# A change to a kernel

A Trainium2 kernel in raw Bass. Each change is traced through the code before it is run; then its result is given, and at the end why.

## The inputs

The reference program's inputs, by name, type and shape:

~~~text
L0_attn_x: float32 [1, 1024, 256]
L0_attn_Wq: float32 [16, 256, 16]
L0_attn_bq: float32 [16, 16]
L0_attn_Wk: float32 [16, 256, 16]
L0_attn_bk: float32 [16, 16]
L0_attn_Wv: float32 [16, 256, 16]
L0_attn_bv: float32 [16, 16]
L0_attn_Wo: float32 [256, 256]
L0_attn_bo: float32 [256]
L0_ffn_router_w: float32 [32, 256]
L0_ffn_router_b: float32 [32]
L0_ffn_gate_w: float32 [32, 192, 256]
L0_ffn_up_w: float32 [32, 192, 256]
L0_ffn_down_w: float32 [32, 256, 192]
L0_ffn_shared_gate_w: float32 [192, 256]
L0_ffn_shared_up_w: float32 [192, 256]
L0_ffn_shared_down_w: float32 [256, 192]
L1_attn_wq: float32 [256, 256]
L1_attn_wk: float32 [256, 256]
L1_attn_wv: float32 [256, 256]
L1_attn_wo: float32 [256, 256]
L1_ffn_w_norm: float32 [256]
L1_ffn_w_router: float32 [256, 32]
L1_ffn_w_gate: float32 [32, 256, 176]
L1_ffn_w_up: float32 [32, 256, 176]
L1_ffn_w_down: float32 [32, 176, 256]
L1_ffn_sw_gate: float32 [256, 704]
L1_ffn_sw_up: float32 [256, 704]
L1_ffn_sw_down: float32 [704, 256]
L1_ffn_w_shared_gate: float32 [256, 1]
~~~

## The kernel

This version passes the check below. Parts that the changes do not touch are left out, as marked.

~~~python
import numpy as np
import concourse.bass as bass
from concourse import mybir
from contextlib import ExitStack
F32 = mybir.dt.float32
BF16 = mybir.dt.bfloat16
I32 = mybir.dt.int32
U32 = mybir.dt.uint32
ALU = mybir.AluOpType
ACT = mybir.ActivationFunctionType
AX = mybir.AxisListType
P = 128
T = 1024
NT = T // P
D = 256
KD = D // P
H = 16
DH = D // H
HG = 4
NG = H // HG
CH = 512
NC = T // CH
TPC = CH // P
E = 32
K = 4
SCALE = DH ** -0.5
LN_EPS = 1e-5
RMS_EPS = 1e-6
BIG = 1.0e30
SKIP = float(1 << 20)
CAP = 128
PARTS = 3
Q_PARTS = (0, 0, 0, 1, 1, 1, 2)
K_PARTS = (0, 1, 2, 0, 1, 2, 0)
LIST_AFTER = (3, 7)
HM = H // KD
NPROD = 7
KQ = NPROD * DH
NSH = 2
KX = KQ + NSH
GP = HG * DH
INTER = (192, 176)
SHARED = (192, 704)
HALF = P // 2
FULL = 1
SFULL = tuple(w // P for w in SHARED)
UPC = 2 * FULL + 1
EW = KD * UPC * P + D
TILES = (64, 32)
E0 = (0, TILES[0])
NR = (E, E + 1)
RING = 4
ROW_RING = 8
OUT_RING = 4
QUARTERS = 4
QT = NT // QUARTERS
R0 = (0, TILES[0] // ROW_RING)
W0 = (0, TILES[0] // RING)
SLOTS_AT = D
GATES_AT = D + K
W = D + 2 * K
def exp_steps():
    out = [(0, b) for b in range(TPC)]
    for b in range(TPC):
        out += [(1, b), (1, TPC + b)]
    return out
STEPS = exp_steps()
NSTEP = len(STEPS)
def max_units():
    units = []
    for i in range(NT):
        if i >= TPC:
            units += [(0, i, hh, 1, 0, CH) for hh in range(HG)]
        w = (i % TPC + 1) * P
        n = {1: 4, 2: 2, 3: 1, 4: 1}[w // P]
        units += [(1, i, hh, n, (i // TPC) * CH, w) for hh in range(0, HG, n)]
    return units
MAX_UNITS = max_units()
NMAX = len(MAX_UNITS)
CHUNK_UNITS = [sum(u[1] < TPC * (c + 1) for u in MAX_UNITS) for c in range(NC)]
RB = 3
PB = 3
OWN_RATE, NEXT_RATE = 4, (5, 4, 4, 4)
OWN_AHEAD, NEXT_AHEAD = 10, 10
ROWS_AT = (6, NSTEP - 2)
# ... lines 86 to 121 left out
SCHEDULE = schedule()
UNITS = [x for x in SCHEDULE if x[0] in ("max", "rows", "turn")]
UNIT_NO = {x: n for n, x in enumerate(UNITS)}
EMPTIED = [sum(y[0] != "rows" for y in UNITS[:n + 1]) for n in range(len(UNITS))]
ROWS_DONE = [sum(y[0] == "rows" for y in UNITS[:n + 1]) for n in range(len(UNITS))]
DIAGONAL = [b >= TPC * c for c, b in STEPS]
def masked_steps(st):
    g, s = divmod(st, NSTEP)
    return g * sum(DIAGONAL) + sum(DIAGONAL[:s + 1])
NORMS = (("attention0a", TPC), ("attention0b", TPC), ("output0", NT), ("experts0", TPC), ("sum0", NT),
         ("attention1", TPC), ("output1", NT), ("experts1", NT), ("sum1", NT))
SCALED = {name: n + 1 for n, (name, _) in enumerate(NORMS)}
NORMED = {name: sum(t for _, t in NORMS[:n]) for n, (name, _) in enumerate(NORMS)}
DVE_PARTS = ((0, 0), (0, 1))
POOL_PARTS = ((1, 0), (1, 1))
TURNS = tuple(f"{x}{L}" for L in range(2) for x in ("a", "y", "f"))
def turned(tag):
    return KD * TURNS.index(tag)
class Chain:
    def __init__(self, eng, sem):
        self.eng, self.sem, self.n = eng, sem, 0
    def step(self, ins):
        self.n += 1
        ins.then_inc(self.sem, 1)
    def wait(self, back=0):
        self.eng.wait_ge(self.sem, self.n - back)
    def link(self, ins):
        self.step(ins)
        self.wait()
def build(nc, a, out):
    ctx = ExitStack()
    with ctx:
        sems = {}
        def S(name):
            if name not in sems:
                sems[name] = ctx.enter_context(nc.semaphore(name))
            return sems[name]
        def left(L, m, j, part):
            who, those = ("pool", POOL_PARTS) if (m, j) in POOL_PARTS else ("dve", DVE_PARTS)
            return S(f"left{part}_{who}"), len(those) * L + those.index((m, j)) + 1
        def max_rows(eng, L, g, c):
            for j in range(NSH):
                eng.dma_start(QA[KQ + j:KQ + j + 1, HG * g:HG * (g + 1), c * CH:(c + 1) * CH],
                              mT[HG * j:HG * (j + 1), c * CH:(c + 1) * CH]).then_inc(S(f"max_rows{L}_{c}"), 16)
        def take_part(eng, L, m, j, part):
            eng.wait_ge(S(f"parts_p{part}_{L}"), 2 * m + j + 1)
            q = qkf(m, j)
            eng.tensor_tensor(q if part == 1 else by_rows(part_of(m, j, 2)), q, by_rows(part_of(m, j, part - 1)),
                              ALU.subtract)\
               .then_inc(left(L, m, j, part)[0], 1)
        def sb(name, shape, dt=F32):
            return ctx.enter_context(nc.sbuf_tensor(name, shape, dt))
        token_rows = [nc.dram_tensor(f"token_rows{L}", (T, W), F32).ap() for L in range(2)]
        acc = [[nc.dram_tensor(f"acc{L}_{x}", (T + P, D), F32).ap() for x in range(2)] for L in range(2)]
        xres = sb("xres", [P, NT, D])
        xn = sb("xn", [P, NT, W])
        xT = sb("xT", [P, KD, T])
# ... lines 179 to 182 left out
        before = sb("before", [P, P], BF16)
# ... lines 184 to 200 left out
        V = sb("V", [P, NT, H, 32])
# ... lines 202 to 206 left out
        QA = sb("QA", [P, H, T], BF16)
        KA = sb("KA", [P, H, T], BF16)
        X = sb("X", [P, 10240])
        def by_rows(t):
            return t.rearrange("p (c n) -> p c n", n=D)
# ... lines 212 to 215 left out
        def qkf(m, j):
            return xn[:, TPC * j:TPC * (j + 1), 0:D] if m else qk_first[:, j, :, :]
        def part_of(m, j, part):
            return (parts_first[:, j, part, :], (parts_q, parts_k)[j][:, part, :])[m]
# ... lines 220 to 233 left out
        esilu = X[:, 2112:2624].rearrange("p (r n) -> p r n", r=2)
        ssilu = X[:, 3072:4096].rearrange("p (r n) -> p r n", r=2)
        shout = X[:, 4096:6144].rearrange("p (t n) -> p t n", t=NT)
        sum_odd = X[:, 6144:8192].rearrange("p (t n) -> p t n", t=NT)
        onehot = X[:, 8192:9216].rearrange("p (t k e) -> p t k e", t=NT, k=K)
        prod = X[:, 9216:10240].rearrange("p (t k e) -> p t k e", t=NT, k=K)
        w_ex = KAf[:, 0:RING * EW].rearrange("p (r n) -> p r n", r=RING)
# ... lines 241 to 244 left out
        def token_parts(L):
            return Vf[:, 2048:2048 + NT * K * TILES[L]].bitcast(BF16)\
                .rearrange("p (t k a n) -> p t k a n", t=NT, k=K, a=2)
        in_tile = X[:, 9216:10240].bitcast(BF16).rearrange("p (t k n) -> p t k n", t=NT, k=K)
        empty = sb("empty", [P, D])
        own_first = sb("own_first", [P, ROW_RING])
        own = sb("own", [P, ROW_RING])
        mine = sb("mine", [P, RING, K])
        egate = sb("egate", [P, RING])
        token = [sb(f"token{L}", [P, TILES[L]], I32) for L in range(2)]
        token_less = X[:, 2624:2624 + TILES[0]]
        filler = X[:, 2688:2688 + TILES[0]]
        iota_e = sb("iota_e", [P, E])
        iota_t = sb("iota_t", [P, TILES[0]])
        iota_p = sb("iota_p", [P, P], BF16)
        after_end = sb("after_end", [E, TILES[0]], BF16)
# ... lines 261 to 276 left out
        tend = sb("tend", [E, 1])
        dest = sb("dest", [P, NT, E])
        slot = sb("slot", [P, NT, K])
        slot_i = sb("slot_i", [P, NT, K], I32)
        place_i = X[:, 2752:2752 + NT * K].bitcast(I32).rearrange("p (t k) -> p t k", t=NT)
        tile_i = X[:, 2784:2784 + NT * K].bitcast(I32).rearrange("p (t k) -> p t k", t=NT)
        place = X[:, 2816:2816 + NT * K // 2].bitcast(BF16).rearrange("p (t k) -> p t k", t=NT)
        tile_no = X[:, 2848:2848 + NT * K].rearrange("p (t k) -> p t k", t=NT)
        texp_i = sb("texp_i", [1, TILES[0]], I32)
        ps = ctx.enter_context(nc.psum_tensor("ps", [P, 8, CH], F32))
        block = ctx.enter_context(nc.Block())
        @block.sync
        def _(sp):
# ... lines 290 to 293 left out
            def attention_weights(L):
                sp.dma_start(w_qkv[:, :, :, :], a[f"qkv{L}"].rearrange("a (k p) n -> p a k n", p=P))\
                  .then_inc(S(f"w_qkv{L}"), 16)
            def output_weights(L):
                sp.dma_start(w_o[:, :, :], a[f"wo{L}"].rearrange("(k p) n -> p k n", p=P)).then_inc(S(f"w_o{L}"), 16)
            def row_of(dst, name, sem):
                n = dst.shape[1]
                sp.dma_start(dst[:, :], a[name].rearrange("(o n) -> o n", o=1).broadcast_to([P, n])).then_inc(sem, 16)
            def expert_constants(L):
                n, f = (2 * SFULL[L] + 1) * P, SFULL[L]
                sp.dma_start(w_rt[:, :, 0:NR[L]], a[f"router{L}"].rearrange("(k p) n -> p k n", p=P))\
                  .then_inc(S(f"w_router{L}"), 16)
                sp.dma_start(w_sgu[:, :, 0:n], a[f"sgu{L}"]).then_inc(S(f"w_shared{L}"), 16)
                sp.dma_start(w_sdn[:, 0:f, :], a[f"sdn{L}"][0:f * P, :].rearrange("(c p) n -> p c n", p=P))\
                  .then_inc(S(f"w_shared{L}"), 16)
                sp.dma_start(w_sdn[0:SHARED[L] - f * P, f, :], a[f"sdn{L}"][f * P:SHARED[L], :])\
                  .then_inc(S(f"w_shared{L}"), 16)
            def zero_sums(L):
                sp.dma_start(acc[L][0][T:T + P, :], empty[:, 0:D]).then_inc(S(f"acc_start{L}"), 16)
                sp.dma_start(acc[L][1].rearrange("(t p) d -> p t d", p=P),
                             empty[:, 0:D].rearrange("p (o d) -> p o d", o=1).broadcast_to([P, NT + 1, D]))\
                  .then_inc(S(f"acc_start{L}"), 16)
            attention_weights(0)
            sp.dma_start(bias_qk[:, :, :], a["bqk"]).then_inc(S("bias_qkv"), 16)
            row_of(bias_v, "bv", S("bias_qkv"))
            for L in range(2):
# ... lines 320 to 340 left out
                for g in range(NG):
                    for c in range(NC if g else 0):
                        sp.wait_ge(S(f"maxT{L}"), NC * g + c + 1)
                        max_rows(sp, L, g, c)
                        if g == 1 and c == 0:
                            output_weights(L)
                            if L == 0:
# ... lines 348 to 351 left out
                                sp.dma_start(sin_t[:, :], a["sin"]).then_inc(S("rope"), 16)
                                sp.wait_ge(S("empty"), 1)
                        if g == 2 and c == 0:
                            for x in range(2, NG):
                                sp.wait_ge(S(f"qa_rows{L}_{x}"), 16 * 2 * NPROD)
                            expert_constants(L)
                if L == 0:
                    zero_sums(0)
                    zero_sums(1)
                rest = INTER[L] - P
                def weights_in(r, e):
                    sp.dma_start(w_ex[:, r, :], a[f"ex{L}"][bass.ds(e, 1)].rearrange("o p n -> (o p) n"))\
                      .then_inc(S(f"w_ex_{r}"), 16)
                    sp.dma_start(w_rest[0:rest, r, :], a[f"dn{L}"][bass.ds(e, 1)].rearrange("o p n -> (o p) n"))\
                      .then_inc(S(f"w_rest_{r}"), 16)
                def expert_of(i):
                    return i if L == 1 else sp.value_load(texp_i[0:1, bass.ds(i, 1)], min_val=0, max_val=E - 1)
                def rows_out():
                    by_token = token_rows[L].rearrange("(t p) n -> p t n", p=P)
                    if L == 0:
                        sp.wait_ge(S("normed"), NORMED["experts0"] + TPC)
                        sp.wait_ge(S("normed_dve"), TPC)
                    else:
                        sp.wait_ge(S("xn_f1"), NT)
                    sp.dma_start(by_token[:, :, 0:D], xn[:, :, 0:D]).then_inc(S("rows_out"), 16)
                    sp.wait_ge(S(f"slot_no{L}"), 1)
                    sp.dma_start(by_token[:, :, D:W], xn[:, :, D:W]).then_inc(S("rows_out"), 16)
# ... lines 379 to 383 left out
                    weights_in(r, expert_of(r))
                if L == 1:
                    rows_out()
                sp.wait_ge(S(f"sh_sb{L}"), NT)
                sp.dma_start(acc[L][0][0:T, :].rearrange("(t p) d -> p t d", p=P), shout).then_inc(S(f"acc_start{L}"), 16)
                with sp.Fori(RING, TILES[L] - RING + 1, RING) as i0:
                    for r in range(RING):
                        e = expert_of(i0 + r)
                        sp.wait_ge(S("e_down"), E0[L] + i0 + (r - RING + 1))
                        weights_in(r, e)
                for x, dst in enumerate((shout, sum_odd)):
                    sp.wait_ge(S(f"added_{x}"), 16 * (E0[L] + TILES[L]) // 2)
                    for n in range(NC):
                        sp.dma_start(dst[:, n * TPC:(n + 1) * TPC, :],
                                     acc[L][x][n * CH:(n + 1) * CH, :].rearrange("(t p) d -> p t d", p=P))\
                          .then_inc(S(f"sums_in{L}_{n}"), 16)
            for n in range(NC):
                sp.wait_ge(S("final"), TPC * (n + 1))
                sp.dma_start(out.rearrange("(t p) d -> p t d", p=P)[:, n * TPC:(n + 1) * TPC, :],
# ... lines 403 to 405 left out
        def _(pool):
            ch = Chain(pool, S("pool_own"))
            ch.step(pool.memset(empty[:, :], 0.0))
            ch.step(pool.iota(own_first[:, :], pattern=[[P, ROW_RING]], base=0, channel_multiplier=1,
                              allow_small_or_imprecise_dtypes=True))
            for t in (identf, identb, mask_q):
                ch.step(pool.memset(t[:, :], 0.0))
            for t in (before, ones, ones_row):
                ch.step(pool.memset(t[:, :], 1.0))
# ... lines 415 to 422 left out
                              allow_small_or_imprecise_dtypes=True))
            ch.wait()
            pool.memset(empty[:, 0:1], 0.0).then_inc(S("empty"), 1)
            for t in (identf, identb):
                ch.step(pool.affine_select(out=t[:, :], in_=t[:, :], compare_op=ALU.not_equal, fill=1.0,
                                           base=0, pattern=[[-1, P]], channel_multiplier=1))
            ch.step(pool.affine_select(out=mask_q[:, :], in_=mask_q[:, :], compare_op=ALU.is_ge, fill=-BIG,
# ... lines 430 to 435 left out
            ch.wait()
            pool.memset(empty[:, 0:1], 0.0).then_inc(S("consts"), 1)
            pool.wait_ge(S("consts"), 1)
            for L in range(2):
                if L == 1:
                    pool.wait_ge(S("e_down"), TILES[0])
                for m in range(KD):
                    if L == 1:
# ... lines 444 to 460 left out
                for st in range(NG * NSTEP):
# ... lines 462 to 467 left out
                    pool.affine_select(out=block_p, in_=block_p, compare_op=ALU.is_ge, fill=0.0, base=0,
                                       pattern=[[0, HG], [1, P]], channel_multiplier=-1).then_inc(S(f"masked{L}"), 1)
                pool.wait_ge(S(f"attn_proj{L}"), NT)
                ch.link(pool.memset(rows, 0.0))
                def rows_in(i):
                    r = i % ROW_RING
                    if i >= ROW_RING:
                        pool.wait_ge(S("e_tr"), E0[L] + i - ROW_RING + 1)
                        pool.wait_ge(S("e_pick"), E0[L] + i - ROW_RING + 1)
                    pool.indirect_dma_start(
                        out=rows[:, r, :], out_offset=None, in_=token_rows[L],
                        in_offset=bass.IndirectOffsetOnAxis(ap=token[L][:, i:i + 1], axis=0),
                        bounds_check=T - 1, oob_is_err=False).then_inc(S(f"rows_{r}"), 16)
                def add_rows(i):
                    pool.wait_ge(S("e_sb"), E0[L] + i + 1)
                    if i >= 2:
                        pool.wait_ge(S(f"added_{i % 2}"), 16 * (E0[L] // 2 + i // 2))
                    pool.indirect_dma_start(
                        out=acc[L][i % 2], out_offset=bass.IndirectOffsetOnAxis(ap=token[L][:, i:i + 1], axis=0),
                        in_=erows[:, i % OUT_RING, :], in_offset=None,
                        compute_op=ALU.add).then_inc(S(f"added_{i % 2}"), 16)
                pool.wait_ge(S("tokens"), L + 1)
                pool.wait_ge(S("rows_out"), 32 * (L + 1))
                for i in range(ROW_RING):
                    rows_in(i)
                pool.wait_ge(S(f"acc_start{L}"), 16 * 3)
                for i in range(TILES[L]):
                    if i + ROW_RING < TILES[L]:
                        rows_in(i + ROW_RING)
                    add_rows(i)
        @block.tensor
        def _(pe):
            pe.wait_ge(S("consts"), 1)
            def turn_out(tag, n):
                return S("xT_act" if n == 0 else "xT_dve"), turned(tag) + KD
            def transposes(tag, src, ready):
                for n in range(NC):
                    pe.wait_ge(*ready[n])
                    for k in range(KD):
                        for i in range(TPC):
                            mm = pe.transpose(ps[:, KD * n + k, i * P:(i + 1) * P],
                                              src[:, TPC * n + i, k * P:(k + 1) * P], identf[:, :])
                        mm.then_inc(S("turned"), 1)
# ... lines 511 to 642 left out
                def shared_up(u):
                    n, j = divmod(u, nsc)
                    if u >= 2:
                        pe.wait_ge(S(f"s_act{L}"), u - 1)
                    for x in range(2 if j < SFULL[L] else 1):
                        col = (x * SFULL[L] + j if j < SFULL[L] else 2 * SFULL[L]) * P
                        for k in range(KD):
                            mm = pe.matmul(ps[:, 2 * (u % 2) + x, :], w_sgu[:, k, col:col + P],
                                           xT[:, k, n * CH:(n + 1) * CH], start=(k == 0), stop=(k == KD - 1))
                    mm.then_inc(S(f"s_gu{L}"), 1)
# ... lines 653 to 674 left out
                def list_tokens():
                    wide = 2 * TILES[L]
                    parts = token_parts(L)
                    for q in range(QUARTERS):
                        pe.wait_ge(S("token_hi"), NT * L + QT * (q + 1))
                        pe.wait_ge(S("listed"), 2 * QUARTERS * L + 2 * (q + 1))
                        for i in range(QT * q, QT * (q + 1)):
                            for k in range(K):
                                mm = pe.matmul(ps[:, 5, 2 * P:2 * P + wide], at_place[:, i, k, :],
                                               parts[:, i, k, :, :].rearrange("p a n -> p (a n)"),
                                               start=(i == 0 and k == 0), stop=(i == NT - 1 and k == K - 1))
                    mm.then_inc(S("token_ps"), 1)
# ... lines 687 to 700 left out
                def e_transpose(blk, r, first):
                    i = blk * ROW_RING + r
                    pe.wait_ge(S(f"rows_{r}"), 16 * (R0[L] + blk + 1))
                    if not (first and r < 2):
                        pe.wait_ge(S("rowsT"), E0[L] + i - 1)
                    for k in range(KD):
                        mm = pe.transpose(ps[:, r % 2, k * P:(k + 1) * P], rows[:, r, k * P:(k + 1) * P], identf[:, :])
                    mm.then_inc(S("e_tr"), 1)
# ... lines 709 to 721 left out
                def e_down(blk, r, first):
                    i = blk * ROW_RING + r
                    w = r % RING
                    pe.wait_ge(S("e_act"), 2 * (E0[L] + i) + 2)
                    pe.wait_ge(S(f"w_rest_{w}"), 16 * (W0[L] + blk * (ROW_RING // RING) + r // RING + 1))
                    if not (first and r < 2):
                        pe.wait_ge(S("e_sb"), E0[L] + i - 1)
                    pe.matmul(ps[:, 4 + r % 2, 0:D], eact[:, r % 2, 0:P], w_ex[:, w, KD * UPC * P:EW],
                              start=True, stop=False)
                    mm = pe.matmul(ps[:, 4 + r % 2, 0:D], eact[0:erest, r % 2, P:2 * P], w_rest[0:erest, w, :],
                                   start=False, stop=True)
                    mm.then_inc(S("e_down"), 1)
                def e_block(blk, first, last):
                    for r in range(ROW_RING):
                        if not (last and r == ROW_RING - 1):
                            e_transpose(blk + (r + 1) // ROW_RING, (r + 1) % ROW_RING, first and r + 1 < ROW_RING)
                        e_up(blk, r, first)
                        if not (first and r == 0):
                            e_down(blk + (-1 if r == 0 else 0), (r - 1) % ROW_RING, first)
# ... lines 741 to 750 left out
        def _(act):
            for L in range(2):
                def xT_copy(tag):
                    for k in range(KD):
                        act.wait_ge(S("turned"), NC * turned(tag) + k + 1)
                        nc.scalar.activation(xT[:, k, 0:CH], ps[:, k, :], ACT.Copy).then_inc(S("xT_act"), 1)
                def norm(i, dst, src):
                    nc.scalar.activation(dst, src, ACT.Identity, bias=shift[:, i:i + 1], scale=rstd[:, i:i + 1])\
                      .then_inc(S("normed"), 1)
# ... lines 760 to 768 left out
                def qk_out(m):
                    for j in range(2):
                        for n in range(NC):
                            u = (m * 2 + j) * NC + n
                            act.wait_ge(S(f"qk_ps{L}"), u + 1)
                            dst = qkf(m, j)[:, 2 * n:2 * n + 2, :]
                            src = by_rows(ps[:, 4 + u % 4, :])
                            if L == 0:
                                ins = nc.scalar.activation(dst, src, ACT.Identity, bias=bias_qk[:, j, m:m + 1])
                            else:
                                ins = nc.scalar.activation(dst, src, ACT.Copy)
                            ins.then_inc(S(f"qk_sb{L}"), 1)
                def split(m, part):
                    for j in range(2):
                        n = 2 * m + j
                        if part == 0 and L == 0:
                            act.wait_ge(S(f"qk_sb{L}"), (n + 1) * NC)
                        if part == 0 and L == 1:
                            act.wait_ge(S("roped"), n + 1)
                        if part == 1:
                            act.wait_ge(*left(L, m, j, 1))
                        nc.scalar.activation(by_rows(part_of(m, j, part)), qkf(m, j), ACT.Copy)\
                          .then_inc(S(f"parts_p{part + 1}_{L}"), 1)
# ... lines 792 to 807 left out
                def exps(st, p):
                    c, b = STEPS[st % NSTEP]
                    off = max(0, b * P - c * CH)
                    act.wait_ge(S(f"sc{L}"), 2 * st + p + 1)
                    if p == 0 and st >= PB:
                        act.wait_ge(S(f"pv{L}"), st - PB + 1)
                    nc.scalar.activation(probs[:, st % PB, 2 * p:2 * p + 2, off:CH], ps[:, 4 + 2 * p:6 + 2 * p, off:CH],
                                         ACT.Exp, scale=SCALE).then_inc(S(f"exp{L}"), 1)
                def pv_copy(n):
                    g, c = divmod(n, NC)
                    act.wait_ge(S(f"pv{L}"), NSTEP * g + (TPC if c == 0 else NSTEP))
                    if n >= 2:
                        act.wait_ge(S(f"unit{L}"), UNIT_NO[("turn", n - 2)] + 1)
                    nc.scalar.activation(pv_sb[:, n % 2, :], ps[:, RB, :], ACT.Copy).then_inc(S(f"pv_sb{L}"), 1)
                for x in SCHEDULE:
                    if x[0] == "score":
                        exps(*x[1:])
                    elif x[0] == "rows":
# ... lines 826 to 829 left out
                        nc.scalar.activation(mT[:, c * CH:(c + 1) * CH], ps[0:NSH * HG, UNIT_NO[x] % RB, :],
                                             ACT.Copy).then_inc(S(f"maxT{L}"), 1)
                        if g == 0:
                            act.wait_ge(S(f"maxT{L}"), c + 1)
# ... lines 834 to 850 left out
                if L == 1:
                    nc.scalar.activation(gall[:, :, :], gall[:, :, :], ACT.Exp).then_inc(S(f"gate_exp{L}"), 1)
                    nc.scalar.activation(sgate[:, :], lg[:, :, E], ACT.Tanh, scale=0.5).then_inc(S("sgate"), 1)
                parts = token_parts(L)
                for u in range(nsc * NC):
                    if u == 2:
                        if L == 0:
                            act.wait_ge(S("in_tile"), 1)
                        for i in range(NT):
                            nc.scalar.activation(parts[:, i, :, 0, :], (in_tile if L == 0 else onehot)[:, i, :, :],
                                                 ACT.Copy, scale=float(i * P - T)).then_inc(S("token_hi"), 1)
                    act.wait_ge(S(f"s_gu{L}"), u + 1)
                    if u >= 2:
                        act.wait_ge(S(f"s_act{L}"), u - 1)
                    if u % nsc < SFULL[L]:
                        ins = nc.scalar.activation(ssilu[:, u % 2, :], ps[:, 2 * (u % 2), :], ACT.Silu)
                    else:
                        ins = nc.scalar.activation(ssilu[HALF:HALF + srest, u % 2, :], ps[0:srest, 2 * (u % 2), :],
                                                   ACT.Silu)
                    ins.then_inc(S(f"s_silu{L}"), 1)
                if L == 0:
                    for i in range(NT):
                        act.wait_ge(S("sh_down0"), i + 1)
                        nc.scalar.activation(shout[:, i, :], ps[:, 6 + i % 2, 0:D], ACT.Copy).then_inc(S("sh_sb0"), 1)
                def e_tile(blk, r, first):
                    i = blk * RING + r
                    act.wait_ge(S("e_tr"), E0[L] + i + 1)
                    if not (first and r < 2):
                        act.wait_ge(S("e_up"), E0[L] + i - 1)
                    nc.scalar.activation(rowsT[:, r % 2, :, :].rearrange("p k n -> p (k n)"),
                                         ps[:, r % 2, 0:D], ACT.Copy).then_inc(S("rowsT"), 1)
                def e_silu(blk, r, first):
                    i = blk * RING + r
                    act.wait_ge(S("e_up"), E0[L] + i + 1)
                    if not (first and r < 2):
                        act.wait_ge(S("e_act"), 2 * (E0[L] + i - 1))
                    nc.scalar.activation(esilu[:, r % 2, 0:P], ps[:, 2 + r % 2, 0:P], ACT.Silu).then_inc(S("e_silu"), 1)
                    nc.scalar.activation(esilu[HALF:HALF + erest, r % 2, P:2 * P], ps[0:erest, 2 + r % 2, 2 * P:3 * P],
                                         ACT.Silu).then_inc(S("e_silu"), 1)
                def e_block(blk, first, last):
                    for r in range(RING):
                        if not (last and r == RING - 1):
                            e_tile(blk + (r + 1) // RING, (r + 1) % RING, first and r + 1 < RING)
                        e_silu(blk, r, first)
# ... lines 895 to 903 left out
        def _(dve):
# ... lines 905 to 919 left out
            def scales(t0, t1):
                ch.wait()
                for i in range(t0, t1):
                    ch.step(v.bn_aggr(mv[:, i, :], stats[:, i, :]))
                ch.wait()
                inv_sqrt(rstd, mv[:, t0:t1, 1], LN_EPS, t0, t1)
                v.scalar_tensor_tensor(shift[:, t0:t1], mv[:, t0:t1, 0], -1.0, rstd[:, t0:t1], ALU.mult, ALU.mult)\
                 .then_inc(S("scaled"), 1)
# ... lines 928 to 942 left out
            def norm_second_half():
                for i in range(TPC, NT):
                    v.tensor_scalar(xn[:, i, 0:D], xres[:, i, :], mv[:, i, 0:1], rstd[:, i:i + 1],
                                    ALU.subtract, ALU.mult).then_inc(S("normed_dve"), 1)
            def xT_copy(tag):
                for k in range(KD):
                    dve.wait_ge(S("turned"), NC * turned(tag) + KD + k + 1)
                    v.tensor_copy(xT[:, k, CH:T], ps[:, KD + k, :]).then_inc(S("xT_dve"), 1)
            halves = (list(range(0, TPC)), list(range(TPC, NT)))
            for L in range(2):
# ... lines 953 to 1057 left out
                def shared_mult(u):
                    n, j = divmod(u, nsc)
                    dve.wait_ge(S(f"s_silu{L}"), u + 1)
                    if j < SFULL[L]:
                        ins = v.tensor_tensor(actv[:, j, n * CH:(n + 1) * CH], ps[:, 2 * (u % 2) + 1, :],
                                              ssilu[:, u % 2, :], ALU.mult)
                    else:
                        up = slice(HALF, HALF + srest)
                        ins = v.tensor_tensor(actv[0:srest, j, n * CH:(n + 1) * CH], ps[up, 2 * (u % 2), :],
                                              ssilu[up, u % 2, :], ALU.mult)
                    ins.then_inc(S(f"s_act{L}"), 1)
# ... lines 1069 to 1100 left out
                else:
# ... lines 1102 to 1104 left out
                    ins = v.tensor_tensor(dest[:, :, :], dest[:, :, :],
                                          tbeg[:, :].rearrange("p (o e) -> p o e", o=1).broadcast_to([P, NT, E]), ALU.add)
                ins.then_inc(S(f"dest_done{L}"), 1)
                dve.wait_ge(S(f"dest_done{L}"), 1)
                ch.link(v.tensor_tensor(prod[:, :, :, :], onehot[:, :, :, :],
                                        dest[:, :, :].rearrange("p t (o e) -> p t o e", o=1)
                                        .broadcast_to([P, NT, K, E]), ALU.mult))
                ch.link(v.tensor_reduce(slot[:, :, :], prod[:, :, :, :], AX.X, ALU.add))
                v.tensor_copy(xn[:, :, SLOTS_AT:GATES_AT], slot[:, :, :]).then_inc(S(f"slot_no{L}"), 1)
                parts = token_parts(L)
                def token_lo(q):
                    those = slice(QT * q, QT * (q + 1))
                    v.tensor_scalar(parts[:, those, :, 1, :], (in_tile if L == 0 else onehot)[:, those, :, :],
                                    own_first[:, 0:1], None, ALU.mult).then_inc(S("listed"), 1)
                def at_places(q):
                    those = slice(QT * q, QT * (q + 1))
                    v.tensor_tensor(at_place[:, those, :, :],
                                    iota_p[:, :].rearrange("p (a b n) -> p a b n", a=1, b=1).broadcast_to([P, QT, K, P]),
                                    place[:, those, :].rearrange("p t (k o) -> p t k o", o=1)
                                    .broadcast_to([P, QT, K, P]), ALU.is_equal).then_inc(S("listed"), 1)
                def tokens():
                    n = TILES[L]
                    less, fill = token_less[:, 0:n], filler[:, 0:n]
                    dve.wait_ge(S("token_ps"), L + 1)
                    ch.link(v.tensor_copy(fill, ps[:, 5, 2 * P + n:2 * P + 2 * n]))
                    ch.link(v.tensor_tensor(less, ps[:, 5, 2 * P:2 * P + n], fill, ALU.add))
                    ch.link(v.tensor_scalar(fill, less, 0.0, own_first[:, 0:1], ALU.is_equal, ALU.mult))
                    v.scalar_tensor_tensor(token[L][:, :], less, float(T), fill, ALU.add, ALU.add)\
                     .then_inc(S("tokens"), 1)
                if L == 0:
                    dve.wait_ge(S("texp_ps"), 1)
                    v.tensor_scalar(texp_i[:, :], ps[0:1, 5, P:P + TILES[0]], float(E - 1), None, ALU.min)\
                     .then_inc(S("tile_expert"), 1)
                    ch.link(v.tensor_copy(slot_i[:, :, :], slot[:, :, :]))
                    ch.step(v.tensor_scalar(place_i, slot_i[:, :, :], P - 1, None, ALU.bitwise_and))
                    ch.link(v.tensor_scalar(tile_i, slot_i[:, :, :], 7, None, ALU.arith_shift_right))
                    ch.step(v.tensor_copy(place, place_i))
                    ch.link(v.tensor_copy(tile_no, tile_i))
                    v.tensor_tensor(in_tile, iota_t[:, :].rearrange("p (a b n) -> p a b n", a=1, b=1)
                                    .broadcast_to([P, NT, K, TILES[0]]),
                                    tile_no.rearrange("p t (k o) -> p t k o", o=1).broadcast_to([P, NT, K, TILES[0]]),
                                    ALU.is_equal).then_inc(S("in_tile"), 1)
                    shared_mult(0)
                    shared_mult(1)
                    dve.wait_ge(S("in_tile"), 1)
                    for q in range(QUARTERS):
                        token_lo(q)
# ... lines 1152 to 1156 left out
                else:
# ... lines 1158 to 1166 left out
                    for i in range(NT):
                        dve.wait_ge(S("sh_down1"), i + 1)
                        v.scalar_tensor_tensor(shout[:, i, :], ps[:, 6 + i % 2, 0:D], sgate[:, i:i + 1], hb[:, i, :],
                                               ALU.mult, ALU.add).then_inc(S("sh_sb1"), 1)
                ch.link(v.tensor_copy(own[:, :], own_first[:, :]))
                def e_pick(blk, r):
                    dve.wait_ge(S(f"rows_{r}"), 16 * (R0[L] + blk + 1))
                    v.scalar_tensor_tensor(mine[:, r % RING, :], rows[:, r, SLOTS_AT:GATES_AT], own[:, r:r + 1],
                                           rows[:, r, GATES_AT:W], ALU.is_equal, ALU.mult).then_inc(S("e_pick"), 1)
                def e_gate(blk, r):
                    i = blk * ROW_RING + r
                    dve.wait_ge(S("e_pick"), E0[L] + i + 1)
                    v.tensor_reduce(egate[:, r % RING:r % RING + 1], mine[:, r % RING, :], AX.X, ALU.add)\
                     .then_inc(S("e_gate"), 1)
                def e_mult(blk, r, first):
                    i = blk * ROW_RING + r
                    dve.wait_ge(S("e_silu"), 2 * (E0[L] + i) + 2)
                    if not (first and r < 2):
                        dve.wait_ge(S("e_down"), E0[L] + i - 1)
                    v.tensor_tensor(eact[:, r % 2, 0:P], ps[:, 2 + r % 2, P:2 * P], esilu[:, r % 2, 0:P], ALU.mult)\
                     .then_inc(S("e_act"), 1)
                    up = slice(HALF, HALF + erest)
                    v.tensor_tensor(eact[0:erest, r % 2, P:2 * P], ps[up, 2 + r % 2, 2 * P:3 * P],
                                    esilu[up, r % 2, P:2 * P], ALU.mult).then_inc(S("e_act"), 1)
                def e_out(blk, r, first):
                    i = blk * ROW_RING + r
                    dve.wait_ge(S("e_down"), E0[L] + i + 1)
                    dve.wait_ge(S("e_gate"), E0[L] + i + 1)
                    if not (first and r < OUT_RING):
                        dve.wait_ge(S(f"added_{r % 2}"), 16 * (E0[L] // 2 + ROW_RING // 2 * blk + (r - OUT_RING) // 2 + 1))
                    v.tensor_scalar(erows[:, r % OUT_RING, :], ps[:, 4 + r % 2, 0:D], egate[:, r % RING:r % RING + 1], None,
                                    ALU.mult).then_inc(S("e_sb"), 1)
                def e_block(blk, first, last):
                    for r in range(ROW_RING):
                        e_pick(blk, r)
                        e_mult(blk, r, first)
                        e_gate(blk, r)
                        if not (first and r == 0):
                            e_out(blk + (-1 if r == 0 else 0), (r - 1) % ROW_RING, first)
                    if not last:
                        v.tensor_scalar(own[:, :], own[:, :], float(ROW_RING * P), None, ALU.add).then_inc(S("own"), 1)
                        dve.wait_ge(S("own"), L * (TILES[0] // ROW_RING - 1) + blk + 1)
                last = TILES[L] // ROW_RING - 1
                e_block(0, True, False)
                with dve.Fori(1, last) as blk:
                    e_block(blk, False, False)
                e_block(last, False, True)
                e_out(last, ROW_RING - 1, False)
                for n, tiles in enumerate(halves):
                    dve.wait_ge(S(f"sums_in{L}_{n}"), 32)
                    t0, t1 = tiles[0], tiles[-1] + 1
                    v.tensor_tensor(shout[:, t0:t1, :], shout[:, t0:t1, :], sum_odd[:, t0:t1, :], ALU.add)\
                     .then_inc(S(f"summed{L}"), 1)
                    dve.wait_ge(S(f"summed{L}"), n + 1)
                    for i in tiles:
                        ch.step(v.bn_stats(stats[:, i, :], shout[:, i, :]))
                scales(0, NT)
                add_normed(f"sum{L}", shout, last=(L == 1))
def kernel(**inputs):
# ... lines 1226 to 1230 left out
    def by_four(w):
        s = w.shape[:-1]
        return np.swapaxes(w.reshape(s + (NG, HG, DH)), -1, -2).reshape(s + (D,))
# ... lines 1234 to 1245 left out
    def up(gate, upw):
        n = gate.shape[-1] // P * P
        fill = [(0, 0)] * (gate.ndim - 1) + [(0, HALF - (gate.shape[-1] - n))]
        both = np.concatenate([gate[..., :n], upw[..., :n], np.pad(gate[..., n:], fill), np.pad(upw[..., n:], fill)],
                              axis=-1)
        return np.swapaxes(both.reshape(both.shape[:-2] + (KD, P, both.shape[-1])), -3, -2)
    def expert(gate, upw, down):
        return np.concatenate([up(gate, upw).reshape(E, P, -1), down[:, :P]], axis=-1)
# ... lines 1254 to 1266 left out
    d["cos"] = np.tile(np.repeat(np.cos(ang).T, HG, axis=0), (2, 1)).astype(np.float32)
    d["sin"] = np.tile(np.repeat((np.sin(ang) * sign).T, HG, axis=0), (2, 1)).astype(np.float32)
    nc = bacc.Bacc("TRN2", target_bir_lowering=False, num_devices=1)
    arrays, args = {}, {}
    for name, x in d.items():
        x = np.ascontiguousarray(x)
        arrays[f"in_{name}"] = x
        args[name] = nc.dram_tensor(f"in_{name}", x.shape, mybir.dt.from_np(x.dtype), kind="ExternalInput").ap()
    out = nc.dram_tensor("out_x", (T, D), F32, kind="ExternalOutput").ap()
# ... lines 1276 to 1279 left out
~~~

## The check

Each version is built for the chip and then run in the instruction-level simulator with its race detector on. The run must end, and the outputs must be finite and agree with the reference within bounds. A version can fail by a data race, a semaphore race, a deadlock, NaN or inf, wrong values, a read of memory that it has not written, or a refusal by the build. The simulator fills memory that was never written with NaN and refuses most reads of bytes that still belong to an earlier tile.

## Change 1, to the kernel above

~~~diff
--- before.py
+++ after.py
@@ -52,6 +52,7 @@
 RING = 4
 ROW_RING = 8
 OUT_RING = 4
+SPARE = 16
 QUARTERS = 4
 QT = NT // QUARTERS
 R0 = (0, TILES[0] // ROW_RING)
@@ -172,7 +173,7 @@
         def sb(name, shape, dt=F32):
             return ctx.enter_context(nc.sbuf_tensor(name, shape, dt))
         token_rows = [nc.dram_tensor(f"token_rows{L}", (T, W), F32).ap() for L in range(2)]
-        acc = [[nc.dram_tensor(f"acc{L}_{x}", (T + P, D), F32).ap() for x in range(2)] for L in range(2)]
+        outs = [nc.dram_tensor(f"outs{L}", (K * T + P, D), F32).ap() for L in range(2)]
         xres = sb("xres", [P, NT, D])
         xn = sb("xn", [P, NT, W])
         xT = sb("xT", [P, KD, T])
@@ -234,7 +235,9 @@
         esilu = X[:, 2112:2624].rearrange("p (r n) -> p r n", r=2)
         ssilu = X[:, 3072:4096].rearrange("p (r n) -> p r n", r=2)
         shout = X[:, 4096:6144].rearrange("p (t n) -> p t n", t=NT)
-        sum_odd = X[:, 6144:8192].rearrange("p (t n) -> p t n", t=NT)
+        Vall = V[:, :, :, :].rearrange("p a b c -> p (a b c)")
+        sums = [t.rearrange("p (t n) -> p t n", t=NT) for t in
+                (X[:, 6144:8192], X[:, 8192:10240], Vall[:, 0:2048], Vall[:, 2048:4096])]
         onehot = X[:, 8192:9216].rearrange("p (t k e) -> p t k e", t=NT, k=K)
         prod = X[:, 9216:10240].rearrange("p (t k e) -> p t k e", t=NT, k=K)
         w_ex = KAf[:, 0:RING * EW].rearrange("p (r n) -> p r n", r=RING)
@@ -252,8 +255,11 @@
         mine = sb("mine", [P, RING, K])
         egate = sb("egate", [P, RING])
         token = [sb(f"token{L}", [P, TILES[L]], I32) for L in range(2)]
+        row_of_slot = [sb(f"row_of_slot{L}", [P, TILES[L]], I32) for L in range(2)]
+        row_limit = sb("row_limit", [P, 1])
         token_less = X[:, 2624:2624 + TILES[0]]
         filler = X[:, 2688:2688 + TILES[0]]
+        token_rows_i = X[:, 2880:2880 + TILES[0]].bitcast(I32)
         iota_e = sb("iota_e", [P, E])
         iota_t = sb("iota_t", [P, TILES[0]])
         iota_p = sb("iota_p", [P, P], BF16)
@@ -308,11 +314,11 @@
                   .then_inc(S(f"w_shared{L}"), 16)
                 sp.dma_start(w_sdn[0:SHARED[L] - f * P, f, :], a[f"sdn{L}"][f * P:SHARED[L], :])\
                   .then_inc(S(f"w_shared{L}"), 16)
-            def zero_sums(L):
-                sp.dma_start(acc[L][0][T:T + P, :], empty[:, 0:D]).then_inc(S(f"acc_start{L}"), 16)
-                sp.dma_start(acc[L][1].rearrange("(t p) d -> p t d", p=P),
-                             empty[:, 0:D].rearrange("p (o d) -> p o d", o=1).broadcast_to([P, NT + 1, D]))\
-                  .then_inc(S(f"acc_start{L}"), 16)
+            def zero_outs():
+                for k in range(K):
+                    sp.dma_start(outs[1][k * T:(k + 1) * T, :].rearrange("(t p) d -> p t d", p=P),
+                                 empty[:, 0:D].rearrange("p (o d) -> p o d", o=1).broadcast_to([P, NT, D]))\
+                      .then_inc(S("outs_zero"), 16)
             attention_weights(0)
             sp.dma_start(bias_qk[:, :, :], a["bqk"]).then_inc(S("bias_qkv"), 16)
             row_of(bias_v, "bv", S("bias_qkv"))
@@ -356,8 +362,7 @@
                                 sp.wait_ge(S(f"qa_rows{L}_{x}"), 16 * 2 * NPROD)
                             expert_constants(L)
                 if L == 0:
-                    zero_sums(0)
-                    zero_sums(1)
+                    zero_outs()
                 rest = INTER[L] - P
                 def weights_in(r, e):
                     sp.dma_start(w_ex[:, r, :], a[f"ex{L}"][bass.ds(e, 1)].rearrange("o p n -> (o p) n"))\
@@ -384,19 +389,18 @@
                     weights_in(r, expert_of(r))
                 if L == 1:
                     rows_out()
-                sp.wait_ge(S(f"sh_sb{L}"), NT)
-                sp.dma_start(acc[L][0][0:T, :].rearrange("(t p) d -> p t d", p=P), shout).then_inc(S(f"acc_start{L}"), 16)
                 with sp.Fori(RING, TILES[L] - RING + 1, RING) as i0:
                     for r in range(RING):
                         e = expert_of(i0 + r)
                         sp.wait_ge(S("e_down"), E0[L] + i0 + (r - RING + 1))
                         weights_in(r, e)
-                for x, dst in enumerate((shout, sum_odd)):
-                    sp.wait_ge(S(f"added_{x}"), 16 * (E0[L] + TILES[L]) // 2)
-                    for n in range(NC):
+                for x in range(OUT_RING):
+                    sp.wait_ge(S(f"written_{x}"), 16 * (E0[L] + TILES[L]) // OUT_RING)
+                for n in range(NC):
+                    for k, dst in enumerate(sums):
                         sp.dma_start(dst[:, n * TPC:(n + 1) * TPC, :],
-                                     acc[L][x][n * CH:(n + 1) * CH, :].rearrange("(t p) d -> p t d", p=P))\
-                          .then_inc(S(f"sums_in{L}_{n}"), 16)
+                                     outs[L][k * T + n * CH:k * T + (n + 1) * CH, :].rearrange("(t p) d -> p t d", p=P))\
+                          .then_inc(S(f"sums_in_{n}"), 16)
             for n in range(NC):
                 sp.wait_ge(S("final"), TPC * (n + 1))
                 sp.dma_start(out.rearrange("(t p) d -> p t d", p=P)[:, n * TPC:(n + 1) * TPC, :],
@@ -408,6 +412,7 @@
             ch.step(pool.memset(empty[:, :], 0.0))
             ch.step(pool.iota(own_first[:, :], pattern=[[P, ROW_RING]], base=0, channel_multiplier=1,
                               allow_small_or_imprecise_dtypes=True))
+            ch.step(pool.memset(row_limit[:, :], float(T)))
             for t in (identf, identb, mask_q):
                 ch.step(pool.memset(t[:, :], 0.0))
             for t in (before, ones, ones_row):
@@ -423,6 +428,7 @@
                               allow_small_or_imprecise_dtypes=True))
             ch.wait()
             pool.memset(empty[:, 0:1], 0.0).then_inc(S("empty"), 1)
+            ch.step(pool.memset(row_limit[0:SPARE, :], 0.0))
             for t in (identf, identb):
                 ch.step(pool.affine_select(out=t[:, :], in_=t[:, :], compare_op=ALU.not_equal, fill=1.0,
                                            base=0, pattern=[[-1, P]], channel_multiplier=1))
@@ -476,25 +482,24 @@
                         pool.wait_ge(S("e_pick"), E0[L] + i - ROW_RING + 1)
                     pool.indirect_dma_start(
                         out=rows[:, r, :], out_offset=None, in_=token_rows[L],
-                        in_offset=bass.IndirectOffsetOnAxis(ap=token[L][:, i:i + 1], axis=0),
+                        in_offset=bass.IndirectOffsetOnAxis(ap=row_of_slot[L][:, i:i + 1], axis=0),
                         bounds_check=T - 1, oob_is_err=False).then_inc(S(f"rows_{r}"), 16)
-                def add_rows(i):
+                def rows_to_outs(i):
                     pool.wait_ge(S("e_sb"), E0[L] + i + 1)
-                    if i >= 2:
-                        pool.wait_ge(S(f"added_{i % 2}"), 16 * (E0[L] // 2 + i // 2))
                     pool.indirect_dma_start(
-                        out=acc[L][i % 2], out_offset=bass.IndirectOffsetOnAxis(ap=token[L][:, i:i + 1], axis=0),
+                        out=outs[L], out_offset=bass.IndirectOffsetOnAxis(ap=token[L][:, i:i + 1], axis=0),
                         in_=erows[:, i % OUT_RING, :], in_offset=None,
-                        compute_op=ALU.add).then_inc(S(f"added_{i % 2}"), 16)
+                        bounds_check=K * T + SPARE - 1, oob_is_err=False).then_inc(S(f"written_{i % OUT_RING}"), 16)
                 pool.wait_ge(S("tokens"), L + 1)
                 pool.wait_ge(S("rows_out"), 32 * (L + 1))
                 for i in range(ROW_RING):
                     rows_in(i)
-                pool.wait_ge(S(f"acc_start{L}"), 16 * 3)
+                if L == 1:
+                    pool.wait_ge(S("outs_zero"), 16 * K)
                 for i in range(TILES[L]):
                     if i + ROW_RING < TILES[L]:
                         rows_in(i + ROW_RING)
-                    add_rows(i)
+                    rows_to_outs(i)
         @block.tensor
         def _(pe):
             pe.wait_ge(S("consts"), 1)
@@ -857,8 +862,10 @@
                         if L == 0:
                             act.wait_ge(S("in_tile"), 1)
                         for i in range(NT):
-                            nc.scalar.activation(parts[:, i, :, 0, :], (in_tile if L == 0 else onehot)[:, i, :, :],
-                                                 ACT.Copy, scale=float(i * P - T)).then_inc(S("token_hi"), 1)
+                            for k in range(K):
+                                ins = nc.scalar.activation(parts[:, i, k, 0, :], (in_tile if L == 0 else onehot)[:, i, k, :],
+                                                           ACT.Copy, scale=float(i * P + (k - K) * T))
+                            ins.then_inc(S("token_hi"), 1)
                     act.wait_ge(S(f"s_gu{L}"), u + 1)
                     if u >= 2:
                         act.wait_ge(S(f"s_act{L}"), u - 1)
@@ -1124,13 +1131,15 @@
                                     .broadcast_to([P, QT, K, P]), ALU.is_equal).then_inc(S("listed"), 1)
                 def tokens():
                     n = TILES[L]
-                    less, fill = token_less[:, 0:n], filler[:, 0:n]
+                    less, fill, token_row = token_less[:, 0:n], filler[:, 0:n], token_rows_i[:, 0:n]
                     dve.wait_ge(S("token_ps"), L + 1)
                     ch.link(v.tensor_copy(fill, ps[:, 5, 2 * P + n:2 * P + 2 * n]))
                     ch.link(v.tensor_tensor(less, ps[:, 5, 2 * P:2 * P + n], fill, ALU.add))
                     ch.link(v.tensor_scalar(fill, less, 0.0, own_first[:, 0:1], ALU.is_equal, ALU.mult))
-                    v.scalar_tensor_tensor(token[L][:, :], less, float(T), fill, ALU.add, ALU.add)\
-                     .then_inc(S("tokens"), 1)
+                    ch.link(v.scalar_tensor_tensor(token[L][:, :], less, float(K * T), fill, ALU.add, ALU.add))
+                    ch.step(v.tensor_scalar(token_row, token[L][:, :], T - 1, None, ALU.bitwise_and))
+                    ch.link(v.tensor_scalar(fill, less, 0.0, row_limit[:, 0:1], ALU.is_equal, ALU.mult))
+                    v.tensor_tensor(row_of_slot[L][:, :], token_row, fill, ALU.add).then_inc(S("tokens"), 1)
                 if L == 0:
                     dve.wait_ge(S("texp_ps"), 1)
                     v.tensor_scalar(texp_i[:, :], ps[0:1, 5, P:P + TILES[0]], float(E - 1), None, ALU.min)\
@@ -1193,7 +1202,8 @@
                     dve.wait_ge(S("e_down"), E0[L] + i + 1)
                     dve.wait_ge(S("e_gate"), E0[L] + i + 1)
                     if not (first and r < OUT_RING):
-                        dve.wait_ge(S(f"added_{r % 2}"), 16 * (E0[L] // 2 + ROW_RING // 2 * blk + (r - OUT_RING) // 2 + 1))
+                        dve.wait_ge(S(f"written_{r % OUT_RING}"),
+                                    16 * (E0[L] // OUT_RING + ROW_RING // OUT_RING * blk + r // OUT_RING))
                     v.tensor_scalar(erows[:, r % OUT_RING, :], ps[:, 4 + r % 2, 0:D], egate[:, r % RING:r % RING + 1], None,
                                     ALU.mult).then_inc(S("e_sb"), 1)
                 def e_block(blk, first, last):
@@ -1213,10 +1223,13 @@
                 e_block(last, False, True)
                 e_out(last, ROW_RING - 1, False)
                 for n, tiles in enumerate(halves):
-                    dve.wait_ge(S(f"sums_in{L}_{n}"), 32)
+                    dve.wait_ge(S(f"sums_in_{n}"), 16 * K * (L + 1))
                     t0, t1 = tiles[0], tiles[-1] + 1
-                    v.tensor_tensor(shout[:, t0:t1, :], shout[:, t0:t1, :], sum_odd[:, t0:t1, :], ALU.add)\
-                     .then_inc(S(f"summed{L}"), 1)
+                    for k in range(K):
+                        ins = v.tensor_tensor(shout[:, t0:t1, :], shout[:, t0:t1, :], sums[k][:, t0:t1, :], ALU.add)
+                        if k < K - 1:
+                            ch.link(ins)
+                    ins.then_inc(S(f"summed{L}"), 1)
                     dve.wait_ge(S(f"summed{L}"), n + 1)
                     for i in tiles:
                         ch.step(v.bn_stats(stats[:, i, :], shout[:, i, :]))
~~~

### Trace

1. The diff in order.
- `SPARE = 16` is new.
- DRAM `acc[L][x]` (1152 rows each) becomes `outs[L]`, 4096 + 128 rows.
- `sum_odd` becomes four views `sums`: X 6144:8192, X 8192:10240, V 0:2048 and V 2048:4096.
- New SBUF: `row_of_slot` (64 and 32 columns), `row_limit` (1 column), and a view `token_rows_i` at X 2880:2944.
- `zero_sums` becomes `zero_outs`, for layer 1 only, on `outs_zero`.
- SP loses the `sh_sb` wait and the copy of `shout`; it gains `written_0..3` waits and eight `sums_in_n` loads a layer.
- Pool: two `row_limit` memsets, a gather through `row_of_slot`, a plain scatter with a bound instead of an accumulate, and no `added` wait.
- ACT: `token_hi` split over k.
- DVE: `tokens`, the `e_out` wait, and the final sums.

2. Token numbers. ACT scales by `i * P + (k - K) * T`: i=0, k=0 gives -4096, and i=7, k=3 gives 896 - 1024 = -128. All are multiples of 128 with at most 32 units, exact in BF16. Adding the low part p, the largest `less` is -1, so zero still means an empty slot. `less + 4096` is k*1024 + token. ANDing with 1023 recovers the token. An empty slot gives 4096 + p, ANDed to p, plus `row_limit`: p + 1024 for p >= 16, beyond `T - 1`, and p for p < 16. The arithmetic closes.

3. Operands of `tokens`. The AND takes I32 in and out with an integer immediate, and the final add mixes I32 and F32 in SBUF. The Trainium skill says that VectorE converts integer operands to FP32 and is exact below 2^24; the largest value here, 4223, is far below. `token[L]` is linked before the AND; the AND is stepped and the following link waits for both. Both results precede the `tokens` increment.

4. `row_limit`. The full memset is stepped, `ch.wait()` follows, then `memset(row_limit[0:SPARE, :], 0.0)` is stepped, and the later `ch.wait()` stands before `consts`. No fault appears.

5. Do padded slots bring NaN? `ch.link(pool.memset(rows, 0.0))` runs in each layer. An ungathered row holds zero or an earlier token's row, whose slot numbers do not equal the current `own`; its gate is zero and its data finite. For p < 16 a real token p is gathered, whose slots do not name an empty slot. The scattered row is zero.

6. Is every row of `outs` that the sums read written? Layer 0 has 4096 assignments and 64 tiles; ceil-padding 32 experts needs at most 64 tiles, so each k*T + t is scattered once. Layer 1 may drop tokens, but `zero_outs` covers all 4096 rows with 4 DMAs, and Pool waits for `16 * K` = 64. Closed by that wait.

7. `written_x` counts. For blk 0, r=4 the wait is 16*(0+0+1) = 16, which is tile 0. For blk 3, r=5 it is 16*(6+1) = 112, the seventh completion in ring slot 1, tile 25, and tile 29 is being written. Blk 7, r=7 gives 16*(14+1) = 240, tile 59. In layer 1, E0 = 64 adds 16 completions. SP's final waits are 256 and then 384. Each semaphore has one DMA in flight, since the next tile of that slot needs DVE's wait. These close.

8. `sums_in_n` takes 4 x 16 = 64 a layer, and DVE waits for 64, then 128, the full total each time. Layer 1 increments follow layer 1's `written` waits, behind DVE's layer 0 wait.

9. Removing the `sh_sb` wait: who orders ACT's `shout` writes in layer 0 before DVE's add? ACT issues them before every `e_silu`, DVE waits on `e_silu`, and ACT is strict FIFO in the Trainium skill's account of queues. The chain reaches the final add. The same FIFO carries the three `parts` activations before each `token_hi` increment.

10. Landing space. The loads start after all `written` totals, hence after `e_down`, `e_gate` and the list matmuls, so the printed X and V tenants are dead. Layer 1 Pool opens with `pool.wait_ge(S("e_down"), TILES[0])`, and what it writes next is in lines left out; whether V is among it cannot be settled here. X 2880:2944 lies between `tile_no` (ends 2880) and `ssilu` (3072); lines 220 to 233 are left out.

11. The scatter. `rows_to_outs(i)` waits only for `e_sb` at i+1. The removed lines were `if i >= 2: pool.wait_ge(S(f"added_{i % 2}"), ...)`, which kept scatters into one `acc` tensor apart. Now tiles i and i+1 both write `outs[L]`, with DVE holding back only tile i+4. Do two tiles name the same bytes? Real assignments are distinct. Empty slots are not: p gives row 4096 + p in every tile, and `bounds_check=K * T + SPARE - 1` = 4111 lets p = 0..15 through.

12. Does that overlap occur? A tile with no tokens has all of slots 0..15 empty. In layer 0, 4096 assignments over 32 experts leave several of the 64 tiles unused unless padding is nearly worst-case; with roughly 40 to 50 in use, the last dozen are empty and consecutive. Tiles 61 and 62 then both write rows 4096..4111. Tile 62's scatter waits for `e_sb` 63, which follows `e_down` and `written_2` for tile 58; none of these follows the completion of scatter 61.

13. Does sharing the Pool queue order them? The Trainium skill's DMA page says that two DMAs through one engine or queue are not ordered in their writes, that nothing orders DMAs across the 16 engines, and that the completion semaphore is the ordering a kernel has. The rows are zero and never read, so values survive, but the two DRAM writes remain unordered. A detector comparing whole tensors would object earlier still, at the first two scatters.

14. Forecast. The numbers, counts and coverage close. The one finding is a write against a write in the spare rows of `outs`, possible wherever consecutive tiles have empty leading slots. It is harmless in value, so a pass remains possible if the detector takes one queue's scatters as ordered or does not follow rows behind an index. On the printed lines a data race is the likelier first report; the hidden Pool lines add a smaller risk of the same kind.

Verdict before the run: it fails with a data race (chance of passing: 48 in 100).

### Result

The version failed with a data race.

~~~text
RaceCondition: Single-core race (core 0)
WRITE(outs0) without proper synchronization with prior op WRITE(outs0) that updates written_2 to 208, but this WRITE only waited on written_2 >= 192. Both are SDMA packets (numbered per (queue, engine) ring, over the whole run, in the order their producers registered them): prior is packet #109 on SWDGE queue 0 (qPoolDynamic) engine 3; current is packet #111 on SWDGE queue 0 (qPoolDynamic) engine 3: same ring (engine 3), but no packet from #109 up to (not including) #111 carries DMB or WB, and a bit on the later packet itself orders nothing before it. Remedy: DMB or WB on the earlier packet (o [cut]
Prior Instruction I-1185 :  PL DMACopy out=[dt.float32@outs0_set:[[256, 4224], [1, 256]]] in=[dt.float32@X_set+512:[[10240, 128], [1, 256]], dt.int32@token0_set+50:[[64, 128], [1, 1]], R[Pool_val_4111_1183]] queue=qPoolDynamic mode=Copy oob_is_err=False cce_op=AluOpType.bypass single_packet=False ant_dge_precooked=False  update:S[written_2]+=16
Current Instruction I-1194 :  PL DMACopy out=[dt.float32@outs0_set:[[256, 4224], [1, 256]]] in=[dt.float32@X_set+768:[[10240, 128], [1, 256]], dt.int32@token0_set+51:[[64, 128], [1, 1]], R[Pool_val_4111_1192]] queue=qPoolDynamic mode=Copy oob_is_err=False cce_op=AluOpType.bypass single_packet=False ant_dge_precooked=False  update:S[written_3]+=16
~~~

## Trying a fix

Steps 11 to 13 found it: the scatters of `token0` columns 50 (`written_2` to 208) and 51 both write `outs0`, and no wait orders them. The bound 4111 admits the shared spare rows. Unused writes are best dropped, which keeps the scatters free of serial waits.

~~~diff
--- before.py
+++ after.py
@@ -490,5 +490,5 @@
                         out=outs[L], out_offset=bass.IndirectOffsetOnAxis(ap=token[L][:, i:i + 1], axis=0),
                         in_=erows[:, i % OUT_RING, :], in_offset=None,
-                        bounds_check=K * T + SPARE - 1, oob_is_err=False).then_inc(S(f"written_{i % OUT_RING}"), 16)
+                        bounds_check=K * T - 1, oob_is_err=False).then_inc(S(f"written_{i % OUT_RING}"), 16)
                 pool.wait_ge(S("tokens"), L + 1)
                 pool.wait_ge(S("rows_out"), 32 * (L + 1))
~~~

Empty slots name 4096 + p, now all beyond 4095, while real assignments name distinct rows, so scatters in flight no longer overlap. A wholly empty tile writes nothing; its count must still arrive, as it did for the wholly out-of-bounds gathers of the passing version. The remaining risk is a later fault that the first one hid, above all Pool's left-out layer 1 lines against the sums loaded into V. Chance of passing: 66 in 100.

The patched version passed the check.

The run confirms that stopping at row 4095 removes the reported race, and that a scatter with its empty slots dropped still completes its count; the patched version was not run on a chip. It cures the fault and adds no wait. It gives up the writes to the spare rows. The 128 extra rows of each `outs[L]` are left with no writer or reader. The feared later fault over V did not appear.

## Why change 1 failed

The deciding rule is in the message and on the Trainium skill's DMA page alike: sharing a ring does not order a later write after an earlier one, so two scatters from Pool must name distinct rows or have a completion wait or an explicit Pool drain between them. The original alternated two `acc` tensors and waited on `added_{i % 2}` before reusing one.

On a chip the writes would be unordered too, but their rows are zero by gate and the sums read only rows 0..4095, so the result would not suffer.

The trace in hindsight. Steps 11 to 13 decided it; the message confirms them at an earlier pair of tiles than the one step 12 worked on.

The result settles step 14's doubt: one queue's scatters are not taken as ordered. The report at tiles 50 and 51, not at the first two scatters, makes it likely that rows behind an index are followed. Step 12's "roughly 40 to 50 in use" was a guess. Step 10 rested on left-out lines; the patched version leaves those landing places as they were, and it passed. The trace named no second definite fault.

To carry over. When a serialised accumulate becomes plain indexed scatters in flight together, work out the row that each padding slot names in every tile: a dump row written by two tiles with no completion wait or explicit Pool drain between them is an unordered write pair even if nobody reads it.
